# A change to a kernel

A Trainium2 kernel in raw Bass. Each change is traced through the code before it is run; then its result is given, and at the end why.

## The inputs

From the reference program:

~~~python
kernel_name = 'mk_xattn_ffn_d1_seqx_r4_502e00'
~~~

The reference program's inputs, by name, type and shape:

~~~text
x: float32 [2, 1024, 256]
ctx_1024: float32 [2, 154, 256]
mask_BxSxS2_bk0: bool [2, 1024, 154]
L0_xattn_W_attn: float32 [256, 512]
L0_ffn_gate_w: float32 [8, 256]
L0_ffn_w1: float32 [8, 256, 256]
L0_ffn_b1: float32 [8, 256]
L0_ffn_w2: float32 [8, 256, 256]
L0_ffn_b2: float32 [8, 256]
L0_ffn_w3: float32 [8, 256, 256]
L0_ffn_b3: float32 [8, 256]
L0_ffn_sw1: float32 [512, 256]
L0_ffn_sw2: float32 [512, 256]
L0_ffn_sw3: float32 [256, 512]
~~~

## The kernel

This version passes the check below. Parts that the changes do not touch are left out, as marked.

~~~python
from contextlib import ExitStack
import concourse.bass as bass
from concourse import mybir
F32 = mybir.dt.float32
F32R = mybir.dt.float32r
BF16 = mybir.dt.bfloat16
I32 = mybir.dt.int32
U8 = mybir.dt.uint8
ALU = mybir.AluOpType
ACT = mybir.ActivationFunctionType
X = mybir.AxisListType.X
P = 128
B, S, D = 2, 1024, 256
KEYS = 154
T = B * S
NT = T // P
TB = NT // B
DC = D // P
LATE = (12, 13, 14)
NOW = NT - len(LATE)
NE, TOP = 8, 2
H = 256
FI = 512
REGION = T + P
FILLER = NE * REGION
ROW = D + 4
NCONST = 17
MAXT = (T * TOP + NE * (P - 1)) // P
SKIP = 1 << 20
EPS = 1e-5
NEG = -3.0e38
def bass_xattn_moe(nc, x, enc_t, mask, w_ctx, w_dec, gate_t, sw12, sw3, w13, w2, bias, out):
    ctx = ExitStack()
    with ctx:
        def sb(name, shape, dt=F32):
            return ctx.enter_context(nc.sbuf_tensor(name, shape, dt))
        def bank(name):
            return ctx.enter_context(nc.psum_tensor(name, [P, 512], F32))
        def sem(name):
            return ctx.enter_context(nc.semaphore(name))
        sorted_rows = nc.dram_tensor("sorted_rows", [FILLER + P, ROW], F32, kind="Internal").ap()
        expert_out = nc.dram_tensor("expert_out", [TOP * T, D], F32, kind="Internal").ap()
        x_all = sb("x_all", [P, NT, D])
# ... lines 44 to 58 left out
        def att(t, e):
            return t[:, e, :, :].rearrange("p c n -> p (c n)")
# ... lines 61 to 66 left out
        ident = sb("ident", [P, P])
# ... lines 68 to 74 left out
        next_row = sb("next_row", [P, NE])
# ... lines 76 to 91 left out
        probs = sb("probs", [P, 2, D])
        psum_p = sb("psum_p", [P, 2])
        prcp = sb("prcp", [P, 2])
# ... lines 95 to 99 left out
        tanh_g = sb("tanh_g", [P, FI])
        gsil = sb("gsil", [P, FI])
        hid = sb("hid", [P, FI])
# ... lines 103 to 116 left out
        rank = sb("rank", [P, 2, NE])
# ... lines 118 to 147 left out
        psHT = bank("psHT")
        psS = bank("psS")
        psG = bank("psG")
        psU = bank("psU")
# ... lines 152 to 180 left out
        s_s, s_sm, s_nm, s_ex, s_rc, s_p = sem("scores"), sem("scores_masked"), sem("negmax_ready"), sem("exp_done"), sem("prcp_ready"), sem("probs_ready")
# ... lines 182 to 184 left out
        s_gl, s_lg = sem("gate_logits"), sem("logits_copied")
        s_g, s_th, s_gs = sem("ffn_g"), sem("tanh_done"), sem("gsil_ready")
        s_u, s_h = sem("ffn_u"), sem("hidden_ready")
        s_ht, s_hh, s_hl = sem("hT_psum"), sem("hT_hi_ready"), sem("hT_lo_ready")
        s_z, s_zd = sem("ffn_z"), sem("z_added")
        s_rt = sem("route_step")
        s_lc = sem("route_shifted")
        s_re = sem("route_exp")
        s_mem = sem("members_ready")
        s_rk = sem("ranks")
        s_rr = sem("ranks_read")
        s_wr = sem("weights_ready")
        s_pos = sem("pos_ready")
# ... lines 198 to 210 left out
        s_c = [sem(f"comb{k}_loaded") for k in range(3)]
        s_c1, s_c2 = sem("comb_first"), sem("comb_done")
# ... lines 213 to 215 left out
        def apart(engine, passed):
            engine.sem_inc(passed, 1)
        def fill(engine, experts):
            engine.wait_ge(s_tab, 1)
            for e in experts:
                r = engine.value_load(fill_i[0:1, e:e + 1], min_val=e * REGION, max_val=e * REGION + T)
                engine.dma_start(sorted_rows[bass.ds(r, P), :], fill_blk[:]).then_inc(s_fill, 16)
        def expert_of(engine, seen, i, u, before):
            key = (i if isinstance(i, int) else u) - before
            if key not in seen:
                seen[key] = engine.value_load(te_i[0:1, bass.ds(i - before, 1)], min_val=0, max_val=NE - 1)
            return seen[key]
        def past_int(i, n):
            return isinstance(i, int) and i >= n
        def past(i, n):
            return not isinstance(i, int) or i >= n
        def tile(t, i):
            if isinstance(i, int):
                return t[:, i, :]
            return t[:, bass.ds(i, 1), :].rearrange("p a d -> p (a d)")
        RSTEPS = 17
        NSET = 5
        wctx_hi = hT_hi[:, :, :].rearrange("p a b -> p (a b)").rearrange("p (c n) -> p c n", c=DC)
        wctx_lo = hT_lo[:, :, :].rearrange("p a b -> p (a b)").rearrange("p (c n) -> p c n", c=DC)
        def setup_parts(n):
            raw = stage[:, n % 2, :]
            if n == 0:
                r = raw[:, 0:B * DC * KEYS].rearrange("p (b c k) -> p b c k", b=B, c=DC)
                return [(r[:, b], encT_hi[:, b, :, 0:KEYS], encT_lo[:, b, :, 0:KEYS]) for b in range(B)]
            if n == 1:
                return [(raw[:, 0:512].rearrange("p (c n) -> p c n", c=DC), wctx_hi, wctx_lo),
                        (raw[:, 512:1024].rearrange("p (c n) -> p c n", c=DC), wdec_hi, wdec_lo)]
            if n < 4:
                return [(raw, sw12_hi[:, n - 2, :], sw12_lo[:, n - 2, :])]
            return [(raw, sw3_hi[:, :, :].rearrange("p c n -> p (c n)"), sw3_lo[:, :, :].rearrange("p c n -> p (c n)"))]
        def w13_raw():
            return stage[:, 1, :]
        def w2_raw():
            return stage[:, 0, 0:DC * D]
        def flat(t, e):
            return t[:, bass.ds(e, 1), :, :].rearrange("p a c n -> p (a c n)")
        def comb(c):
            return bias_all[:, :, :].rearrange("p e n -> p (e n)").rearrange("p (k s t d) -> p k s t d", k=3, s=TOP, t=4)[:, c % 3]
        w13_raw7 = [xn[:, :, :].rearrange("p a d -> p (a d)"), probs[:, :, :].rearrange("p a d -> p (a d)")]
        w2_raw7 = mask_words[:, 0:DC * D]
        @block.sync
        def _(sp):
            xv = x.rearrange("b (p t) d -> p b t d", t=TB)
            sp.dma_start(x_all[:, 0:2, :], xv[:, 0, 0:2, :]).then_inc(s_x[0], 16)
            sp.dma_start(stage[:, 0, 0:B * DC * KEYS].rearrange("p (b c k) -> p b c k", b=B, c=DC),
                         enc_t.rearrange("b (c p) k -> p b c k", p=P)).then_inc(s_ld[0], 16)
# ... lines 267 to 273 left out
            def load_w13(e):
                sp.dma_start(w13_raw().rearrange("p (c n) -> p c n", c=DC), w13.rearrange("e (c p) n -> p e c n", p=P)[:, bass.ds(e, 1)].rearrange("p a c n -> p (a c) n")).then_inc(s_ld[1], 16)
            def load_w2(e):
                sp.dma_start(w2_raw().rearrange("p (c n) -> p c n", c=DC), w2.rearrange("e (c p) n -> p e c n", p=P)[:, bass.ds(e, 1)].rearrange("p a c n -> p (a c) n")).then_inc(s_ld[0], 16)
# ... lines 278 to 301 left out
            def load_rows(j, k, reuse):
                if reuse is not None:
                    sp.wait_ge(s_ix, reuse)
                r = sp.value_load(trow_i[0:1, bass.ds(j, 1)], min_val=0, max_val=FILLER)
                sp.dma_start(rin[:, k, :], sorted_rows[bass.ds(r, P), :]).then_inc(s_rin[k], 16)
# ... lines 307 to 317 left out
            def load_comb(c):
                for s in range(TOP):
                    sp.dma_start(comb(c)[:, s], yv[:, s, c // 2, (c % 2) * 4:(c % 2) * 4 + 4, :]).then_inc(s_c[c % 3], 16)
# ... lines 321 to 325 left out
            for c in range(4):
                sp.wait_ge(s_c2, c + 1)
                sp.dma_start(ov[:, c // 2, (c % 2) * 4:(c % 2) * 4 + 4, :], x_all[:, 4 * c:4 * c + 4, :]).then_inc(s_out, 16)
            sp.wait_ge(s_out, 64)
        @block.tensor
        def _(pe):
            def three(o, lh, ll, rh, rl, start, stop):
                pe.matmul(o, lh, rh, start=start, stop=False)
                pe.matmul(o, lh, rl, start=False, stop=False)
                return pe.matmul(o, ll, rh, start=False, stop=stop)
            def enc_w():
                pe.wait_ge(s_pad, 2)
                for b in range(B):
                    for k in range(2):
                        o = [psG, psU][b][:, k * D:(k + 1) * D]
                        for c in range(DC):
                            ks = slice(k * P, (k + 1) * P)
                            mm = three(o, encT_hi[:, b, c, ks], encT_lo[:, b, c, ks], wctx_hi[:, c], wctx_lo[:, c], c == 0, c == DC - 1)
                    mm.then_inc(s_ew, 1)
            def transpose_xn(t, k):
                pe.wait_ge(s_xn, t + 1)
                for c in range(DC):
                    mm = pe.transpose(psX[:, c * P:(c + 1) * P], xn[:, k, c * P:(c + 1) * P], ident[:])
                mm.then_inc(s_t1, 1)
            def batch(t, b):
                if isinstance(b, int):
                    return t[:, b]
                return t[:, bass.ds(b, 1)].rearrange("p a c k -> p (a c) k")
            def step(i, u4, p, b, attn=True, norm=True, gate=True, ffn=True, last=True, nxt=True):
                u = u4 % 2
                n = NOW if past_int(i, NT + 1) else i - 1
                if attn:
                    pe.wait_ge(s_xl, i + 1)
                    if past(i, 1):
                        pe.wait_ge(s_sm, i)
                    if past(i, 4):
                        pe.wait_ge(s_zd, i - 3)
                    for c in range(DC):
                        mm = three(psS[:, 0:KEYS], xT_hi[:, c], xT_lo[:, c], batch(encT_hi, b)[:, c, 0:KEYS], batch(encT_lo, b)[:, c, 0:KEYS], c == 0, c == DC - 1)
# ... lines 365 to 381 left out
                if ffn:
                    if past(i, 3):
                        pe.wait_ge(s_gs, n - 1)
                    for c in range(DC):
                        mm = three(psG[:, :], x2T_hi[:, c], x2T_lo[:, c], sw12_hi[:, c, 0:FI], sw12_lo[:, c, 0:FI], c == 0, c == DC - 1)
                    mm.then_inc(s_g, 1)
                    if past(i, 3):
                        pe.wait_ge(s_h, n - 1)
                    for c in range(DC):
                        mm = three(psU[:, :], x2T_hi[:, c], x2T_lo[:, c], sw12_hi[:, c, FI:2 * FI], sw12_lo[:, c, FI:2 * FI], c == 0, c == DC - 1)
                    mm.then_inc(s_u, 1)
                if last:
                    pe.wait_ge(s_hl, NOW if past_int(i, NT + 2) else i - 2)
                    if attn:
                        pe.wait_ge(s_sm, i + 1)
# ... lines 397 to 399 left out
                if attn:
                    pe.wait_ge(s_p, i + 1)
                    for c in range(2):
                        mm = pe.transpose(psPT[:, c * P:(c + 1) * P], probs[:, u, c * P:(c + 1) * P], ident[:])
# ... lines 404 to 410 left out
                        mm = pe.transpose(psX2[:, c * P:(c + 1) * P], x2[:, c * P:(c + 1) * P], ident[:])
                    mm.then_inc(s_t2, 1)
                if nxt:
                    if u == 1 and past(i, 5):
                        pe.wait_ge(s_rr, p - 1)
                    transpose_xn(i + 1, 1 - u)
                if ffn:
                    pe.wait_ge(s_h, n)
                    for c in range(4):
                        mm = pe.transpose(psHT[:, c * P:(c + 1) * P], hid[:, c * P:(c + 1) * P], ident[:])
                    mm.then_inc(s_ht, 1)
                if attn:
                    pe.wait_ge(s_pl, i + 1)
                    if not past(i, 1):
                        pe.wait_ge(s_ewl, 2)
                    for c in range(2):
                        mm = three(psO[:, 0:D], pT_hi[:, c], pT_lo[:, c], batch(encW_hi, b)[:, c], batch(encW_lo, b)[:, c], False, c == 1)
                    mm.then_inc(s_o, 1)
            def ranks(n):
                pe.wait_ge(s_mem, n)
                m0, m1 = member[:, 0, :], member[:, 1, :]
                pe.matmul(psX[:, 256:264], earlier[:], m0, start=True, stop=True)
                pe.matmul(psX[:, 264:272], earlier[:], m1, start=True, stop=False)
                pe.matmul(psX[:, 264:272], ones[:], m0, start=False, stop=True)
                pe.matmul(psX[:, 272:280], ones[:], m0, start=True, stop=False)
                pe.matmul(psX[:, 272:280], ones[:], m1, start=False, stop=True).then_inc(s_rk, 1)
            pe.wait_ge(s_const, NCONST)
            transpose_xn(0, 0)
# ... lines 439 to 447 left out
            with pe.Fori(1, NT // 4 - 1) as q:
                for u in range(4):
                    step(4 * q + u, u, 2 * q + u // 2, q - 1)
            for i in range(12, NT):
                step(i, i % 4, i // 2, 1, ffn=i - 2 < LATE[0], last=i - 3 < LATE[0], nxt=i + 1 < NT)
            step(16, 0, 8, 1, attn=False, ffn=False, last=False, nxt=False)
            step(17, 1, 8, 1, attn=False, norm=False, last=False, nxt=False)
            ranks(NT // 2)
            step(18, 2, 9, 1, attn=False, norm=False, gate=False, ffn=False, nxt=False)
            pe.wait_ge(s_tab, 3)
            def estep(seen, i, u, q, new=True, up=True, down=True):
                if new:
                    k = u % 4
                    pe.wait_ge(s_rin[k], 16 * (q + 1))
                    if past(i, 1):
                        pe.wait_ge(s_el, i)
                    for c in range(DC):
                        mm = pe.transpose(psXe[:, c * P:(c + 1) * P], rin[:, k, c * P:(c + 1) * P], ident[:])
                    mm.then_inc(s_te, 1)
                elif up:
                    pe.wait_ge(s_el, i)
                if down:
                    pe.wait_ge(s_si, i - 2)
                    for c in range(DC):
                        mm = pe.transpose(psHe[:, c * P:(c + 1) * P], ehid[:, (u - 3) % 2, c * P:(c + 1) * P], ident[:])
                    mm.then_inc(s_the, 1)
                if up:
                    if isinstance(i, int) and i == 1:
                        pe.wait_ge(s_llo, 5)
                        apart(pe, s_pp)
                    k = (u - 1) % 2
                    e = expert_of(pe, seen, i, u, 1)
                    wh = w13_hi[:, bass.ds(e, 1)].rearrange("p a c n -> p (a c) n")
                    wl = w13_lo[:, bass.ds(e, 1)].rearrange("p a c n -> p (a c) n")
                    for c in range(DC):
                        mm = three(psUe[k][:, :], eT_hi[k][:, c], eT_lo[k][:, c], wh[:, c], wl[:, c], c == 0, c == DC - 1)
                    mm.then_inc(s_up, 1)
                if down:
                    k = (u - 3) % 2
                    e = expert_of(pe, seen, i, u, 3)
                    wh = w2_hi[:, bass.ds(e, 1)].rearrange("p a c n -> p (a c) n")
                    wl = w2_lo[:, bass.ds(e, 1)].rearrange("p a c n -> p (a c) n")
                    pe.wait_ge(s_hel, i - 2)
                    for c in range(DC):
                        mm = three(psYe[k][:, 0:D], ehT_hi[k][:, c], ehT_lo[k][:, c], wh[:, c], wl[:, c], c == 0, c == DC - 1)
                    mm.then_inc(s_dn, 1)
# ... lines 494 to 503 left out
            def late_x2T(j):
                if j > 0:
                    pe.wait_ge(s_x2l, NT + j)
                for c in range(DC):
                    mm = pe.transpose(psX2[:, c * P:(c + 1) * P], xn2[:, j, c * P:(c + 1) * P], ident[:])
                mm.then_inc(s_t2, 1)
            def late_first(j, ps, part, read, done):
                hi, lo = late_x[j]
                pe.wait_ge(s_x2l, NT + j + 1)
                if j > 0:
                    pe.wait_ge(read, NOW + j)
                for c in range(DC):
                    cols = slice(part * FI, (part + 1) * FI)
                    mm = three(ps[:, :], hi[:, c], lo[:, c], sw12_hi[:, c, cols], sw12_lo[:, c, cols], c == 0, c == DC - 1)
                mm.then_inc(done, 1)
            def late_g(j):
                late_first(j, psX, 0, s_th, s_g)
            def late_u(j):
                late_first(j, psPT, 1, s_h, s_u)
            def late_hT(j):
                pe.wait_ge(s_h, NOW + j + 1)
                for c in range(4):
                    mm = pe.transpose(psHT[:, c * P:(c + 1) * P], late_hid[j][:, c * P:(c + 1) * P], ident[:])
                mm.then_inc(s_ht, 1)
            def late_z(j):
                pe.wait_ge(s_hl, NOW + j + 1)
                pe.wait_ge(s_yb, MAXT)
                if j > 1:
                    pe.wait_ge(s_zd, NOW + j - 1)
                for c in range(4):
                    mm = three(late_ps_z[j][:, 0:D], hT_hi[:, c], hT_lo[:, c], sw3_hi[:, c], sw3_lo[:, c], c == 0, c == 3)
                mm.then_inc(s_z, 1)
# ... lines 536 to 557 left out
            def setup(n):
                act.wait_ge(s_ld[n % 2], [16, 32, 32, 48, 48][n])
                for raw, hi, _ in setup_parts(n):
                    mm = act.activation(hi, raw, ACT.Copy)
                mm.then_inc(s_shi, 1)
            def evac(done, t, out, ps, ready):
                act.wait_ge(done, t)
                act.activation(out, ps, ACT.Copy).then_inc(ready, 1)
            def evac_xT(t):
                evac(s_t1, t + 1, xT_hi[:, :, :], psX[:, 0:D].rearrange("p (c n) -> p c n", c=DC), s_xh)
            def evac_hT(n):
                evac(s_ht, n, hT_hi[:, :, :], psHT[:, :].rearrange("p (c n) -> p c n", c=4), s_hh)
            def step(i, u, p, attn=True, norm=True, ffn=True, nxt=True, hidden=True):
                n = NOW if past_int(i, NT + 1) else i - 1
                if attn:
                    act.wait_ge(s_nm, i + 1)
                    if past(i, 2):
                        act.wait_ge(s_tp, i - 1)
                    act.activation(probs[:, u, 0:KEYS], smk[:], ACT.Exp, bias=negmax[:, 0:1],
                                   accum_out=psum_p[:, u:u + 1]).then_inc(s_ex, 1)
                if attn and not past(i, 1):
                    for b in range(B):
                        act.wait_ge(s_ew, b + 1)
                        act.activation(encW_hi[:, b].rearrange("p c n -> p (c n)"), [psG, psU][b][:, :], ACT.Copy).then_inc(s_ewh, 1)
                if u == 1 and past(i, 3):
                    act.wait_ge(s_lc, p)
                    act.activation(ex[:, :, :], ex[:, :, :], ACT.Exp).then_inc(s_re, 1)
                if ffn:
                    act.wait_ge(s_g, n)
                    if past(i, 3):
                        act.wait_ge(s_gs, n - 1)
                    act.activation(tanh_g[:], psG[:, :], ACT.Tanh, scale=0.5).then_inc(s_th, 1)
                if attn:
                    evac(s_tp, i + 1, pT_hi[:, :, :], psPT[:, 0:256].rearrange("p (c n) -> p c n", c=2), s_ph)
                if norm:
                    evac(s_t2, i, x2T_hi[:, :, :], psX2[:, 0:D].rearrange("p (c n) -> p c n", c=DC), s_x2h)
                if nxt:
                    evac_xT(i + 1)
                if ffn and hidden:
                    evac_hT(n)
                if u == 0 and past(i, 4):
                    scale(p - 1, i % 4)
                if u == 1 and past(i, 3) and not past_int(i, 14):
                    split_hi(p - 1)
            def split_hi(e):
                for k, (wh, raw) in ((1, (w13_hi, w13_raw())), (0, (w2_hi, w2_raw()))):
                    act.wait_ge(s_ld[k], 16 * (e + 4))
                    act.activation(flat(wh, e), raw, ACT.Copy).then_inc(s_ehi, 1)
            def scale(n, slot):
                act.wait_ge(s_rt, RSTEPS * (n - 1) + 11)
                if past(n, 2):
                    for k in range(4):
                        act.wait_ge(s_sc[k], 16 * (n - 1))
                if not isinstance(n, int):
                    apart(act, s_pa)
                for t in range(2):
                    for c in range(TOP):
                        k = 2 * t + c
                        act.activation(rows[:, k, 0:D], tile(xn2, slot + t), ACT.Copy, scale=wgt[:, c, t:t + 1]).then_inc(s_row, 1)
# ... lines 617 to 647 left out
            def estep(i, u, q, new=True, up=True, down=True):
                if new:
                    k = u % 2
                    evac(s_te, i + 1, eT_hi[k][:, :, :], psXe[:, 0:D].rearrange("p (c n) -> p c n", c=DC), s_eh)
                if down:
                    k = (u - 3) % 2
                    evac(s_the, i - 2, ehT_hi[k], psHe[:, 0:H].rearrange("p (c n) -> p c n", c=DC), s_heh)
                if up:
                    act.wait_ge(s_ub, i)
                    act.activation(ehid[:, (u - 1) % 2, :], u13[(u - 1) % 4][:, 0:H], ACT.Silu).then_inc(s_si, 1)
# ... lines 658 to 664 left out
            def late_x2T(j):
                evac(s_t2, NT + j + 1, late_x[j][0][:, :, :], psX2[:, 0:D].rearrange("p (c n) -> p c n", c=DC), s_x2h)
            def late_silu(j):
                act.wait_ge(s_g, NOW + j + 1)
                if j < 2:
                    act.wait_ge(s_yo, MAXT - 2 + j)
                else:
                    act.wait_ge(s_h, NOW + j - 1)
                act.activation(late_sil[j], psX[:, :], ACT.Silu).then_inc(s_th, 1)
# ... lines 674 to 683 left out
        def _(v):
            for t in (encT_hi, encT_lo):
                v.memset(t.bitcast(F32)[:, :, :, KEYS:256], 0.0).then_inc(s_pad, 1)
            v.memset(probs[:, :, KEYS:256], 0.0).then_inc(s_pad, 1)
            def ln1_stats(a, b):
                for t in range(a, b):
                    v.bn_stats(st1[:, t % TB, :], x_all[:, t, :]).then_inc(s_bn1, 1)
                v.wait_ge(s_bn1, b)
                for t in range(a, b):
                    v.bn_aggr(mv1[:, t, :], st1[:, t % TB, :]).then_inc(s_mv1, 1)
            def ln1_apply(t, k):
                if past(t, 2):
                    v.wait_ge(s_t1, t - 1)
                m, r = ((mv1[:, t, 0:1], rstd1[:, t:t + 1]) if isinstance(t, int) else
                        (mv1[:, bass.ds(t, 1), 0:1].rearrange("p a b -> p (a b)"), rstd1[:, bass.ds(t, 1)]))
                v.tensor_scalar(xn[:, k, :], xt(t), m, r, ALU.subtract, ALU.mult).then_inc(s_xn, 1)
            def xt(t):
                return tile(x_all, t)
            def setup(n):
                v.wait_ge(s_shi, n + 1)
                for raw, hi, lo in setup_parts(n):
                    mm = v.tensor_tensor(lo, raw, hi.bitcast(F32), ALU.subtract)
                mm.then_inc(s_slo, 1)
            def lo(ready_hi, n, out, ps, hi, ready):
                v.wait_ge(ready_hi, n)
                v.tensor_tensor(out, ps, hi.bitcast(F32), ALU.subtract).then_inc(ready, 1)
            def lo_xT(t):
                lo(s_xh, t + 1, xT_lo[:, :, :], psX[:, 0:D].rearrange("p (c n) -> p c n", c=DC), xT_hi[:, :, :], s_xl)
            def lo_hT(n):
                lo(s_hh, n, hT_lo[:, :, :], psHT[:, :].rearrange("p (c n) -> p c n", c=4), hT_hi[:, :, :], s_hl)
            def add_z(t, n):
                v.wait_ge(s_z, n)
                v.scalar_tensor_tensor(out=xt(t), in0=psS[:, D:2 * D], scalar=0.5, in1=xt(t), op0=ALU.mult, op1=ALU.add).then_inc(s_zd, 1)
            def enc_w_lo():
                for b in range(B):
                    v.wait_ge(s_ewh, b + 1)
                    v.tensor_tensor(encW_lo[:, b].rearrange("p c n -> p (c n)"), [psG, psU][b][:, :],
                                    encW_hi[:, b].rearrange("p c n -> p (c n)").bitcast(F32), ALU.subtract).then_inc(s_ewl, 1)
            def step(i, u, p, attn=True, norm=True, gate=True, ffn=True, last=True, nxt=True):
                n = NOW if past_int(i, NT + 1) else i - 1
                begun = u == 1 and past(i, 3)
                later = u == 0 and past(i, 4)
                if norm:
                    v.wait_ge(s_o, i)
                    v.tensor_tensor(xt(i - 1), psO[:, 0:D], xt(i - 1), ALU.add).then_inc(s_x1, 1)
                    if later:
                        route(p - 1, 5)
# ... lines 731 to 743 left out
                if attn:
                    v.wait_ge(s_s, i + 1)
                    if past(i, 1):
                        v.wait_ge(s_ex, i)
                    v.scalar_tensor_tensor(out=smk[:], in0=mt(i), scalar=NEG, in1=psS[:, 0:KEYS], op0=ALU.mult, op1=ALU.add).then_inc(s_sm, 1)
                    if later:
                        route(p - 1, 7)
                    v.wait_ge(s_sm, i + 1)
                    v.tensor_reduce(negmax[:], smk[:], X, ALU.max, negate=True).then_inc(s_nm, 1)
                elif later:
                    route(p - 1, 7)
                if later:
                    route(p - 1, 8)
                if u == 1 and past(i, 5):
                    place(p - 1)
                if gate:
                    v.wait_ge(s_gl, i - 1)
                    v.tensor_copy(logit[:, u, :], psX2[:, D:D + NE]).then_inc(s_lg, 1)
                if begun:
                    route(p, 0)
                if norm:
                    v.wait_ge(s_rs2, i)
                    if u == 1 and past(i, 5):
                        v.wait_ge(s_row, 4 * (p - 1))
                    v.tensor_scalar(tile(xn2, (i - 1) % 4), xt(i - 1), mv2[:, 0:1], rstd2[:, 0:1], ALU.subtract, ALU.mult).then_inc(s_xn2, 1)
                if begun:
                    route(p, 1)
                if later:
                    route(p - 1, 9)
                if attn:
                    v.wait_ge(s_ex, i + 1)
                    v.reciprocal(prcp[:, u:u + 1], psum_p[:, u:u + 1]).then_inc(s_rc, 1)
                    if later:
                        route(p - 1, 10)
                    v.wait_ge(s_rc, i + 1)
                    v.tensor_scalar(probs[:, u, 0:KEYS], probs[:, u, 0:KEYS], prcp[:, u:u + 1], None, ALU.mult).then_inc(s_p, 1)
                elif later:
                    route(p - 1, 10)
                if later:
                    route(p - 1, 11)
                if attn and not past(i, 1):
                    v.wait_ge(s_x[1], 16)
                    ln1_stats(2, TB)
                    enc_w_lo()
                if nxt:
                    ln1_apply(i + 1, 1 - u)
                if later:
                    route(p - 1, 12)
                if ffn:
                    v.wait_ge(s_th, n)
                    v.scalar_tensor_tensor(out=gsil[:], in0=tanh_g[:], scalar=1.0, in1=psG[:, :], op0=ALU.add, op1=ALU.mult).then_inc(s_gs, 1)
                if begun:
                    route(p, 2)
                if later:
                    route(p - 1, 13)
                if ffn:
                    v.wait_ge(s_u, n)
                    v.wait_ge(s_gs, n)
                    if past(i, 3):
                        v.wait_ge(s_ht, n - 1)
                    v.tensor_tensor(hid[:], gsil[:], psU[:, :], ALU.mult).then_inc(s_h, 1)
                if begun:
                    route(p, 3)
                if later:
                    route(p - 1, 14)
                if last:
                    add_z(i - 3, i - 2)
# ... lines 811 to 822 left out
            def mt(t):
                return tile(mask_sb, t)
            def over_e(a):
                return a.unsqueeze(2).to_broadcast([P, 2, NE])
            def route(n, k):
                if k == 0:
                    v.wait_ge(s_lg, 2 * n)
                elif k == 1:
                    v.wait_ge(s_rt, RSTEPS * (n - 1) + 1)
                elif k == 2:
                    v.wait_ge(s_re, n)
                else:
                    v.wait_ge(s_rt, RSTEPS * (n - 1) + k - 1)
                if k == 5 and past(n, 2):
                    v.wait_ge(s_row, 4 * (n - 1))
                s = 0 if k < 11 else 1
                src = score if k < 11 else rest
                if k == 0:
                    v.tensor_reduce(rmax[:], logit[:, :, :], X, ALU.max).then_inc(s_rt, 1)
                elif k == 1:
                    v.tensor_tensor(ex[:, :, :], logit[:, :, :], over_e(rmax[:]), ALU.subtract).then_inc(s_lc, 1)
                elif k == 2:
                    v.tensor_reduce(rsum[:], ex[:, :, :], X, ALU.add).then_inc(s_rt, 1)
                elif k == 3:
                    v.reciprocal(rrcp[:], rsum[:]).then_inc(s_rt, 1)
                elif k == 4:
                    v.tensor_tensor(score[:, :, :], ex[:, :, :], over_e(rrcp[:]), ALU.mult).then_inc(s_rt, 1)
                elif k in (5, 11):
                    v.tensor_reduce(wgt[:, s, :], src[:, :, :], X, ALU.max).then_inc(s_rt, 1)
                elif k in (6, 12):
                    v.tensor_tensor(cand[:, :, :], src[:, :, :], over_e(wgt[:, s, :]), ALU.is_equal).then_inc(s_rt, 1)
                elif k in (7, 13):
                    v.tensor_tensor(cand[:, :, :], cand[:, :, :], desc[:, :, :], ALU.mult).then_inc(s_rt, 1)
                elif k in (8, 14):
                    v.tensor_reduce(first[:], cand[:, :, :], X, ALU.max).then_inc(s_rt, 1)
                elif k in (9, 15):
                    v.tensor_tensor(hot[:, s, :, :], cand[:, :, :], over_e(first[:]), ALU.is_equal).then_inc(s_rt, 1)
                elif k == 10:
                    v.scalar_tensor_tensor(out=rest[:, :, :], in0=hot[:, 0, :, :], scalar=-2.0, in1=score[:, :, :], op0=ALU.mult, op1=ALU.add).then_inc(s_rt, 1)
                elif k == 16:
                    v.tensor_tensor(member[:, :, :], hot[:, 0, :, :], hot[:, 1, :, :], ALU.add).then_inc(s_mem, 1)
            def place(n):
                base = RSTEPS * (n - 1) + 15
                v.wait_ge(s_rk, n)
                v.tensor_tensor(rank[:, :, :], psX[:, 256:272].rearrange("p (t e) -> p t e", t=2),
                                next_row[:, :].unsqueeze(1).to_broadcast([P, 2, NE]), ALU.add).then_inc(s_rt, 1)
                v.wait_ge(s_rt, base + 1)
                v.tensor_tensor(next_row[:, :], psX[:, 272:280], next_row[:, :], ALU.add).then_inc(s_rr, 1)
                v.tensor_tensor(rsel[:, :, :, :].rearrange("p s t e -> p s (t e)"), hot[:, :, :, :].rearrange("p s t e -> p s (t e)"),
                                rank[:, :, :].rearrange("p t e -> p (t e)").unsqueeze(1).to_broadcast([P, TOP, 2 * NE]), ALU.mult).then_inc(s_rt, 1)
                v.wait_ge(s_rt, base + 2)
                if past(n, 2):
                    for k in range(4):
                        v.wait_ge(s_sc[k], 16 * (n - 1))
                with nc.allow_low_precision(reason="one row number of each sum, under 2^24, is not 0: exact"):
                    v.tensor_reduce(pos_i[:, :, :], rsel[:, :, :, :], X, ALU.add).then_inc(s_pos, 1)
            v.wait_ge(s_x[0], 16)
            ln1_stats(0, 2)
# ... lines 881 to 903 left out
            with v.Fori(3, NT // 2 - 1) as p:
                for u in range(2):
                    step(2 * p + u, u, p)
            step(14, 0, 7, ffn=False)
            step(15, 1, 7, ffn=False, last=False, nxt=False)
            step(16, 0, 8, attn=False, ffn=False, last=False, nxt=False)
            step(17, 1, 8, attn=False, norm=False, last=False, nxt=False)
            for k in range(5, 17):
                route(NT // 2, k)
            place(NT // 2)
            done = [0]
            def chain(ins):
                done[0] += 1
                ins.then_inc(s_tb, 1)
                v.wait_ge(s_tb, done[0])
            v.wait_ge(s_rr, NT // 2)
            chain(v.tensor_tensor(cnt[:], next_row[0:1, :], base_row[:], ALU.subtract))
            v.tensor_copy(fill_i[:], next_row[0:1, :]).then_inc(s_tab, 1)
            chain(v.tensor_tensor(over[:, :, :], cnt[:].unsqueeze(2).to_broadcast([1, NE, NT]), m128[:, :, :], ALU.is_gt))
            chain(v.tensor_reduce(ntile[:], over[:, :, :], X, ALU.add))
            chain(v.tensor_tensor(cumx[:, :, :], ntile[:].unsqueeze(1).to_broadcast([1, NE, NE]), upto[:, :, :], ALU.mult))
            chain(v.tensor_reduce(cum[:], cumx[:, :, :], X, ALU.add))
            chain(v.tensor_tensor(ended, tile_no[:, :, :], cum[:].unsqueeze(1).to_broadcast([1, MAXT, NE]), ALU.is_ge))
            chain(v.tensor_reduce(te[:], ended, X, ALU.add))
            chain(v.tensor_tensor(ended, ended, ntile[:].unsqueeze(1).to_broadcast([1, MAXT, NE]), ALU.mult))
            chain(v.tensor_reduce(tstart[:], ended, X, ALU.add))
            chain(v.tensor_tensor(trow[:], tile_no[:, :, 0], tstart[:], ALU.subtract))
            chain(v.tensor_scalar(trow2[:], te[:], float(REGION), None, ALU.mult))
            chain(v.scalar_tensor_tensor(out=trow2[:], in0=trow[:], scalar=128.0, in1=trow2[:], op0=ALU.mult, op1=ALU.add))
            v.tensor_scalar(te_i[:], te[:], float(NE - 1), None, ALU.min).then_inc(s_tab, 1)
            v.tensor_scalar(trow_i[:], trow2[:], float(FILLER), None, ALU.min).then_inc(s_tab, 1)
            lo_hT(NOW)
            v.wait_ge(s_lhi, 1)
# ... lines 937 to 942 left out
            v.wait_ge(s_tab, 3)
            def estep(seen, i, u, q, new=True, up=True, down=True, dest=True):
                if dest:
                    k = (u - 2) % 4
                    if past(i, 6):
                        v.wait_ge(s_ys[k], 16 * (q - 1 if u < 2 else q))
                        if not isinstance(i, int):
                            apart(v, s_pv)
                    v.tensor_copy(dest_row[:, k:k + 1], rin[:, k, D:D + 1].bitcast(I32)).then_inc(s_ix, 1)
                if new:
                    k = u % 2
                    lo(s_eh, i + 1, eT_lo[k][:, :, :], psXe[:, 0:D].rearrange("p (c n) -> p c n", c=DC), eT_hi[k][:, :, :], s_el)
                if down:
                    k = (u - 3) % 2
                    lo(s_heh, i - 2, ehT_lo[k], psHe[:, 0:H].rearrange("p (c n) -> p c n", c=DC), ehT_hi[k], s_hel)
                if up:
                    e = expert_of(v, seen, i, u, 1)
                    v.wait_ge(s_up, i)
                    if past(i, 5):
                        v.wait_ge(s_yo, i - 4)
                    v.tensor_tensor(u13[(u - 1) % 4][:, 0:2 * H], psUe[(u - 1) % 2][:, :],
                                    bias_all[:, bass.ds(e, 1), 0:2 * H].rearrange("p a n -> p (a n)"), ALU.add).then_inc(s_ub, 1)
                if down:
                    e = expert_of(v, seen, i, u, 3)
                    v.wait_ge(s_dn, i - 2)
                    if past(i, 5) and not up:
                        v.wait_ge(s_yo, i - 4)
                    v.tensor_tensor(yb[:, (u - 3) % 2, :], psYe[(u - 3) % 2][:, 0:D],
                                    bias_all[:, bass.ds(e, 1), 2 * H:3 * H].rearrange("p a n -> p (a n)"), ALU.add).then_inc(s_yb, 1)
            seen = {}
            for i in range(8):
# ... lines 974 to 981 left out
            def late_lo(j):
                lo(s_x2h, NT + j + 1, late_x[j][1][:, :, :], psX2[:, 0:D].rearrange("p (c n) -> p c n", c=DC), late_x[j][0][:, :, :], s_x2l)
            def late_hidden(j):
                v.wait_ge(s_th, NOW + j + 1)
                v.wait_ge(s_u, NOW + j + 1)
                if j < 2:
                    v.wait_ge(s_yo, MAXT)
                else:
                    v.wait_ge(s_ht, NOW + j - 1)
                v.tensor_tensor(late_hid[j], late_sil[j], psPT[:, :], ALU.mult).then_inc(s_h, 1)
            def late_add_z(j):
                v.wait_ge(s_z, NOW + j + 1)
                v.tensor_tensor(xt(LATE[j]), late_ps_z[j][:, 0:D], xt(LATE[j]), ALU.add).then_inc(s_zd, 1)
            def combine(c):
                v.wait_ge(s_c[c % 3], 32 if c < 3 else 64)
                v.tensor_tensor(x_all[:, 4 * c:4 * c + 4, :], x_all[:, 4 * c:4 * c + 4, :], comb(c)[:, 0], ALU.add).then_inc(s_c1, 1)
                v.wait_ge(s_c1, c + 1)
                v.tensor_tensor(x_all[:, 4 * c:4 * c + 4, :], x_all[:, 4 * c:4 * c + 4, :], comb(c)[:, 1], ALU.add).then_inc(s_c2, 1)
            late_lo(0)
            late_lo(1)
            late_hidden(0)
            late_lo(2)
            lo_hT(NOW + 1)
            late_hidden(1)
            late_add_z(0)
            lo_hT(NOW + 2)
            combine(0)
            late_hidden(2)
            late_add_z(1)
            lo_hT(NOW + 3)
            combine(1)
            combine(2)
            late_add_z(2)
            v.wait_ge(s_zd, NT)
            combine(3)
        @block.gpsimd
        def _(g):
            made = [0]
            def make(ins):
                made[0] += 1
                return ins.then_inc(s_const, 1)
# ... lines 1023 to 1041 left out
            def rstd1_of(a, b, n):
                g.wait_ge(s_mv1, b)
                g.tensor_scalar(ve1[:, a:b], mv1[:, a:b, 1], EPS, None, ALU.add).then_inc(s_ve1, 1)
                g.wait_ge(s_ve1, n)
                g.tensor_tensor(rstd1[:, a:b], ve1[:, a:b], nhalf[:, 0:1].to_broadcast([P, b - a]), ALU.pow).then_inc(s_rs1, 1)
            def rstd2_of(n):
                g.wait_ge(s_mv2, n)
                if not isinstance(n, int):
                    apart(g, s_pg)
                g.tensor_scalar(ve2[:], mv2[:, 1:2], EPS, None, ALU.add).then_inc(s_ve2, 1)
                g.wait_ge(s_ve2, n)
                g.tensor_tensor(rstd2[:], ve2[:], nhalf[:], ALU.pow).then_inc(s_rs2, 1)
            def step(i, u, p, norm=True):
                if norm:
                    rstd2_of(i)
                if u == 0 and past(i, 4):
                    if not past_int(i, 15):
                        split_lo(p - 2)
                    dests(p - 1, i - 4)
                if u == 1 and past(i, 5):
                    scatter(p - 1)
            def dests(n, t):
                if past(n, 2):
                    for k in range(4):
                        g.wait_ge(s_sc[k], 16 * (n - 1))
                    apart(g, s_pg)
                d = dest_i[:, t:t + 2, :] if isinstance(t, int) else dest_i[:, bass.ds(t, 2), :]
                g.tensor_copy(rows[:, :, D].bitcast(I32), d.rearrange("p a s -> p (a s)")).then_inc(s_dst, 1)
# ... lines 1070 to 1082 left out
            def split_lo(e):
                for k, (wh, wl, raw) in enumerate(((w13_hi, w13_lo, w13_raw()), (w2_hi, w2_lo, w2_raw()))):
                    g.wait_ge(s_ehi, 2 * e + 1 + k)
                    g.tensor_tensor(flat(wl, e), raw, flat(wh, e).bitcast(F32), ALU.subtract).then_inc(s_elo, 1)
# ... lines 1087 to 1104 left out
            def ytail(j, k, n, s):
                g.wait_ge(s_yb, n)
                if s is not None:
                    g.wait_ge(s_ys[k], s)
                g.tensor_tensor(yout[k], yb[:, k % 2, :], u13[k][:, H:2 * H], ALU.mult).then_inc(s_yo, 1)
                g.wait_ge(s_yo, n)
                apart(g, s_pg)
                g.indirect_dma_start(out=expert_out, out_offset=bass.IndirectOffsetOnAxis(ap=dest_row[:, k:k + 1], axis=0),
                                     in_=yout[k], in_offset=None, bounds_check=TOP * T - 1, oob_is_err=False).then_inc(s_ys[k], 16)
            for j in range(4):
                ytail(j, j, j + 1, None)
            with g.Fori(1, 9) as q:
                for k in range(4):
                    ytail(None, k, 4 * q + k + 1, 16 * q)
            for j in range(36, MAXT):
                ytail(j, j % 4, j + 1, 16 * (j // 4))
def kernel(x, ctx_1024, mask_BxSxS2_bk0, L0_xattn_W_attn, L0_ffn_gate_w, L0_ffn_w1, L0_ffn_b1,
           L0_ffn_w2, L0_ffn_b2, L0_ffn_w3, L0_ffn_b3, L0_ffn_sw1, L0_ffn_sw2, L0_ffn_sw3):
    import concourse.bacc as bacc
    import numpy as np
    from concourse.bass_utils import run_bass_kernel_spmd
    w_attn = np.asarray(L0_xattn_W_attn)
    laid = {
        "x": np.asarray(x),
        "enc_t": np.asarray(ctx_1024).transpose(0, 2, 1),
        "mask": np.asarray(mask_BxSxS2_bk0),
        "w_ctx": w_attn[:, :D].T,
        "w_dec": w_attn[:, D:].T,
        "gate_t": np.asarray(L0_ffn_gate_w).T,
        "sw12": np.concatenate([np.asarray(L0_ffn_sw1).T, np.asarray(L0_ffn_sw2).T], axis=1),
        "sw3": np.asarray(L0_ffn_sw3).T,
        "w13": np.concatenate([np.asarray(L0_ffn_w1).transpose(0, 2, 1), np.asarray(L0_ffn_w3).transpose(0, 2, 1)], axis=2),
        "w2": np.asarray(L0_ffn_w2).transpose(0, 2, 1),
        "bias": np.concatenate([np.asarray(L0_ffn_b1), np.asarray(L0_ffn_b3), np.asarray(L0_ffn_b2)], axis=1),
    }
    nc = bacc.Bacc("TRN2", target_bir_lowering=False, num_devices=1)
    arrays = {name: np.ascontiguousarray(a) for name, a in laid.items()}
    args = [nc.dram_tensor(name, a.shape, mybir.dt.from_np(a.dtype), kind="ExternalInput").ap() for name, a in arrays.items()]
    args.append(nc.dram_tensor("out", (B, S, D), F32, kind="ExternalOutput").ap())
    bass_xattn_moe(nc, *args)
    r = run_bass_kernel_spmd(nc, [arrays], core_ids=[0])
    return r.results[0]["out"]
~~~

## The check

Each version is built for the chip and then run in the instruction-level simulator with its race detector on. The run must end, and the outputs must be finite and agree with the reference within bounds. A version can fail by a data race, a semaphore race, a deadlock, NaN or inf, wrong values, a read of memory that it has not written, or a refusal by the build. The simulator fills memory that was never written with NaN and refuses most reads of bytes that still belong to an earlier tile.

## Change 1, to the kernel above

~~~diff
--- before.py
+++ after.py
@@ -351,7 +351,12 @@
                 if isinstance(b, int):
                     return t[:, b]
                 return t[:, bass.ds(b, 1)].rearrange("p a c k -> p (a c) k")
-            def step(i, u4, p, b, attn=True, norm=True, gate=True, ffn=True, last=True, nxt=True):
+            def transpose_hidden(n):
+                pe.wait_ge(s_h, n)
+                for c in range(4):
+                    mm = pe.transpose(psHT[:, c * P:(c + 1) * P], hid[:, c * P:(c + 1) * P], ident[:])
+                mm.then_inc(s_ht, 1)
+            def step(i, u4, p, b, attn=True, norm=True, gate=True, ffn=True, last=True, nxt=True, hidden=True):
                 u = u4 % 2
                 n = NOW if past_int(i, NT + 1) else i - 1
                 if attn:
@@ -414,11 +419,8 @@
                     if u == 1 and past(i, 5):
                         pe.wait_ge(s_rr, p - 1)
                     transpose_xn(i + 1, 1 - u)
-                if ffn:
-                    pe.wait_ge(s_h, n)
-                    for c in range(4):
-                        mm = pe.transpose(psHT[:, c * P:(c + 1) * P], hid[:, c * P:(c + 1) * P], ident[:])
-                    mm.then_inc(s_ht, 1)
+                if ffn and hidden:
+                    transpose_hidden(n)
                 if attn:
                     pe.wait_ge(s_pl, i + 1)
                     if not past(i, 1):
@@ -451,8 +453,9 @@
             for i in range(12, NT):
                 step(i, i % 4, i // 2, 1, ffn=i - 2 < LATE[0], last=i - 3 < LATE[0], nxt=i + 1 < NT)
             step(16, 0, 8, 1, attn=False, ffn=False, last=False, nxt=False)
-            step(17, 1, 8, 1, attn=False, norm=False, last=False, nxt=False)
+            step(17, 1, 8, 1, attn=False, norm=False, last=False, nxt=False, hidden=False)
             ranks(NT // 2)
+            transpose_hidden(NOW)
             step(18, 2, 9, 1, attn=False, norm=False, gate=False, ffn=False, nxt=False)
             pe.wait_ge(s_tab, 3)
             def estep(seen, i, u, q, new=True, up=True, down=True):
@@ -714,13 +717,22 @@
             def add_z(t, n):
                 v.wait_ge(s_z, n)
                 v.scalar_tensor_tensor(out=xt(t), in0=psS[:, D:2 * D], scalar=0.5, in1=xt(t), op0=ALU.mult, op1=ALU.add).then_inc(s_zd, 1)
+            def gated(n):
+                v.wait_ge(s_th, n)
+                v.scalar_tensor_tensor(out=gsil[:], in0=tanh_g[:], scalar=1.0, in1=psG[:, :], op0=ALU.add, op1=ALU.mult).then_inc(s_gs, 1)
+            def hidden(n):
+                v.wait_ge(s_u, n)
+                v.wait_ge(s_gs, n)
+                if past(n, 2):
+                    v.wait_ge(s_ht, n - 1)
+                v.tensor_tensor(hid[:], gsil[:], psU[:, :], ALU.mult).then_inc(s_h, 1)
             def enc_w_lo():
                 for b in range(B):
                     v.wait_ge(s_ewh, b + 1)
                     v.tensor_tensor(encW_lo[:, b].rearrange("p c n -> p (c n)"), [psG, psU][b][:, :],
                                     encW_hi[:, b].rearrange("p c n -> p (c n)").bitcast(F32), ALU.subtract).then_inc(s_ewl, 1)
             def step(i, u, p, attn=True, norm=True, gate=True, ffn=True, last=True, nxt=True):
-                n = NOW if past_int(i, NT + 1) else i - 1
+                n = i - 1
                 begun = u == 1 and past(i, 3)
                 later = u == 0 and past(i, 4)
                 if norm:
@@ -754,31 +766,33 @@
                     route(p - 1, 7)
                 if later:
                     route(p - 1, 8)
-                if u == 1 and past(i, 5):
-                    place(p - 1)
                 if gate:
                     v.wait_ge(s_gl, i - 1)
                     v.tensor_copy(logit[:, u, :], psX2[:, D:D + NE]).then_inc(s_lg, 1)
                 if begun:
                     route(p, 0)
+                if attn:
+                    v.wait_ge(s_ex, i + 1)
+                    v.reciprocal(prcp[:, u:u + 1], psum_p[:, u:u + 1]).then_inc(s_rc, 1)
+                    if begun:
+                        route(p, 1)
+                    if later:
+                        route(p - 1, 9)
+                    v.wait_ge(s_rc, i + 1)
+                    v.tensor_scalar(probs[:, u, 0:KEYS], probs[:, u, 0:KEYS], prcp[:, u:u + 1], None, ALU.mult).then_inc(s_p, 1)
+                elif begun:
+                    route(p, 1)
+                elif later:
+                    route(p - 1, 9)
+                if later:
+                    route(p - 1, 10)
                 if norm:
                     v.wait_ge(s_rs2, i)
                     if u == 1 and past(i, 5):
                         v.wait_ge(s_row, 4 * (p - 1))
                     v.tensor_scalar(tile(xn2, (i - 1) % 4), xt(i - 1), mv2[:, 0:1], rstd2[:, 0:1], ALU.subtract, ALU.mult).then_inc(s_xn2, 1)
-                if begun:
-                    route(p, 1)
-                if later:
-                    route(p - 1, 9)
-                if attn:
-                    v.wait_ge(s_ex, i + 1)
-                    v.reciprocal(prcp[:, u:u + 1], psum_p[:, u:u + 1]).then_inc(s_rc, 1)
-                    if later:
-                        route(p - 1, 10)
-                    v.wait_ge(s_rc, i + 1)
-                    v.tensor_scalar(probs[:, u, 0:KEYS], probs[:, u, 0:KEYS], prcp[:, u:u + 1], None, ALU.mult).then_inc(s_p, 1)
-                elif later:
-                    route(p - 1, 10)
+                if u == 1 and past(i, 5):
+                    place(p - 1)
                 if later:
                     route(p - 1, 11)
                 if attn and not past(i, 1):
@@ -790,18 +804,13 @@
                 if later:
                     route(p - 1, 12)
                 if ffn:
-                    v.wait_ge(s_th, n)
-                    v.scalar_tensor_tensor(out=gsil[:], in0=tanh_g[:], scalar=1.0, in1=psG[:, :], op0=ALU.add, op1=ALU.mult).then_inc(s_gs, 1)
+                    gated(n)
                 if begun:
                     route(p, 2)
                 if later:
                     route(p - 1, 13)
                 if ffn:
-                    v.wait_ge(s_u, n)
-                    v.wait_ge(s_gs, n)
-                    if past(i, 3):
-                        v.wait_ge(s_ht, n - 1)
-                    v.tensor_tensor(hid[:], gsil[:], psU[:, :], ALU.mult).then_inc(s_h, 1)
+                    hidden(n)
                 if begun:
                     route(p, 3)
                 if later:
@@ -907,7 +916,7 @@
             step(14, 0, 7, ffn=False)
             step(15, 1, 7, ffn=False, last=False, nxt=False)
             step(16, 0, 8, attn=False, ffn=False, last=False, nxt=False)
-            step(17, 1, 8, attn=False, norm=False, last=False, nxt=False)
+            step(17, 1, 8, attn=False, norm=False, ffn=False, last=False, nxt=False)
             for k in range(5, 17):
                 route(NT // 2, k)
             place(NT // 2)
@@ -920,8 +929,10 @@
             chain(v.tensor_tensor(cnt[:], next_row[0:1, :], base_row[:], ALU.subtract))
             v.tensor_copy(fill_i[:], next_row[0:1, :]).then_inc(s_tab, 1)
             chain(v.tensor_tensor(over[:, :, :], cnt[:].unsqueeze(2).to_broadcast([1, NE, NT]), m128[:, :, :], ALU.is_gt))
+            gated(NOW)
             chain(v.tensor_reduce(ntile[:], over[:, :, :], X, ALU.add))
             chain(v.tensor_tensor(cumx[:, :, :], ntile[:].unsqueeze(1).to_broadcast([1, NE, NE]), upto[:, :, :], ALU.mult))
+            hidden(NOW)
             chain(v.tensor_reduce(cum[:], cumx[:, :, :], X, ALU.add))
             chain(v.tensor_tensor(ended, tile_no[:, :, :], cum[:].unsqueeze(1).to_broadcast([1, MAXT, NE]), ALU.is_ge))
             chain(v.tensor_reduce(te[:], ended, X, ALU.add))
@@ -993,8 +1004,9 @@
                 v.wait_ge(s_z, NOW + j + 1)
                 v.tensor_tensor(xt(LATE[j]), late_ps_z[j][:, 0:D], xt(LATE[j]), ALU.add).then_inc(s_zd, 1)
             def combine(c):
-                v.wait_ge(s_c[c % 3], 32 if c < 3 else 64)
-                v.tensor_tensor(x_all[:, 4 * c:4 * c + 4, :], x_all[:, 4 * c:4 * c + 4, :], comb(c)[:, 0], ALU.add).then_inc(s_c1, 1)
+                if c == 3:
+                    v.wait_ge(s_c[c % 3], 64)
+                    v.tensor_tensor(x_all[:, 4 * c:4 * c + 4, :], x_all[:, 4 * c:4 * c + 4, :], comb(c)[:, 0], ALU.add).then_inc(s_c1, 1)
                 v.wait_ge(s_c1, c + 1)
                 v.tensor_tensor(x_all[:, 4 * c:4 * c + 4, :], x_all[:, 4 * c:4 * c + 4, :], comb(c)[:, 1], ALU.add).then_inc(s_c2, 1)
             late_lo(0)
@@ -1005,13 +1017,13 @@
             late_hidden(1)
             late_add_z(0)
             lo_hT(NOW + 2)
+            late_hidden(2)
             combine(0)
-            late_hidden(2)
             late_add_z(1)
             lo_hT(NOW + 3)
             combine(1)
+            late_add_z(2)
             combine(2)
-            late_add_z(2)
             v.wait_ge(s_zd, NT)
             combine(3)
         @block.gpsimd
@@ -1118,6 +1130,10 @@
                     ytail(None, k, 4 * q + k + 1, 16 * q)
             for j in range(36, MAXT):
                 ytail(j, j % 4, j + 1, 16 * (j // 4))
+            g.wait_ge(s_zd, NOW)
+            for c in range(3):
+                g.wait_ge(s_c[c % 3], 32)
+                g.tensor_tensor(x_all[:, 4 * c:4 * c + 4, :], x_all[:, 4 * c:4 * c + 4, :], comb(c)[:, 0], ALU.add).then_inc(s_c1, 1)
 def kernel(x, ctx_1024, mask_BxSxS2_bk0, L0_xattn_W_attn, L0_ffn_gate_w, L0_ffn_w1, L0_ffn_b1,
            L0_ffn_w2, L0_ffn_b2, L0_ffn_w3, L0_ffn_b3, L0_ffn_sw1, L0_ffn_sw2, L0_ffn_sw3):
     import concourse.bacc as bacc
~~~

### Trace

1. The hunks, in order.
   - PE: `transpose_hidden(n)` is factored out (`hid` to psHT, `s_h`, `s_ht`). `step` gains `hidden`, step 17 passes False, and `transpose_hidden(NOW)` follows `ranks(NT // 2)`.
   - V: `gated(n)` and `hidden(n)` are factored out, and `n` becomes `i - 1`.
   - V `step`: `place(p - 1)` leaves its place before the gate copy. The reciprocal and probs scaling (`s_rc`, `s_p`), with `route(p, 1)`, `route(p - 1, 9)` and `route(p - 1, 10)`, move ahead of the xn2 write, and `place` now follows xn2.
   - V step 17 gets `ffn=False`; `gated(NOW)` and `hidden(NOW)` go between the table `chain` calls.
   - V `combine`: the first add remains for c == 3 only. `late_hidden(2)` moves ahead of `combine(0)`, and `late_add_z(2)` ahead of `combine(2)`.
   - GpSimd: after `ytail`, a wait on `s_zd` and three adds into `x_all`, each incrementing `s_c1`.

2. PE tail. NOW = 16 - 3 = 13. PE step 17 issues psG and psU and increments `s_g` and `s_u` to 13. It then runs `ranks(8)`, which waits `s_mem` 8. V gives that in `route(8, 16)`, before `place(8)` waits `s_rk` 8. Afterwards V reaches `gated(13)` (`s_th` 13 from the ACT tanh) and `hidden(13)` (`s_u` 13, `s_gs` 13, `s_ht` 12). PE's `transpose_hidden(13)` waits `s_h` 13 after ranks, so this stretch by itself has no cycle. PE step 18 still waits `s_hl` 13 before using the transposed values. Whether `hid` shares bytes with another buffer is in left-out lines and is not judged.

3. `gated` and `hidden` counts. The old condition `past(i, 3)` with n = i - 1 is `past(n, 2)`. At i = 3, n = 2: both wait `s_ht` 1. At i = 13, n = 12: both wait `s_ht` 11. The RAW on `gsil` keeps its `s_gs` wait. The value of `n` differs only at i = 17, where the printed ffn work is now off. This closes for the printed lines.

4. V step, probs moved ahead of xn2. The scaling waits `s_ex` i+1 and `s_rc` i+1, the same as before. The xn2 write keeps `s_rs2` i and `s_row` 4(p-1). At i = 5, p = 2 the latter is `s_row` 4, from `scale(1)`, which waits `s_rt` 11. That is reached in pair 1's route steps at i = 4, so this move alone blocks nothing.

5. V step, order of `place` against `route`. Every printed increment of `s_rt` is on V. `route` increments it for k = 0 and k = 2 to 15; k = 1 goes to `s_lc` and k = 16 to `s_mem`. That is 15 per pair. `place` adds two, the rank add and the rsel product. 15 + 2 = 17 = `RSTEPS`. The constant `base = RSTEPS * (n - 1) + 15` in `place` agrees: for n = 1 it is 15, the count just before `place(1)`.

6. First trips by hand, old order.
   - i = 3, p = 1: `route(1, 0)` brings `s_rt` to 1, and `route(1, 1)` waits `RSTEPS * 0 + 1` = 1. k = 2, 3 and 4 follow, giving 4. There is no `place`, since i is under 5.
   - i = 4 runs pair 1's remaining route steps: `s_rt` 15.
   - i = 5, p = 2: `place(1)` takes it to 17, `route(2, 0)` to 18, and `route(2, 1)` waits 17 * 1 + 1 = 18. The wait is met.

7. The same trips in the new order. Trips i = 3 and i = 4 are unchanged in count, since `place` is not called there. At i = 5, `s_rt` is 15. Is the order of `place(1)` and pair 2 still what the counts assume? The new code reads:
   - gate copy, then `if begun: route(p, 0)`. Its wait is `s_lg` 4, and its increment takes `s_rt` to 16.
   - `if attn:` the reciprocal, then `if begun: route(p, 1)`. Its wait is `v.wait_ge(s_rt, RSTEPS * (n - 1) + 1)` with n = 2, which is 18.
   - only after that come the probs scaling, xn2 and `place(p - 1)`, which would supply the missing two increments.

   16 is below 18, and both missing increments stand behind this wait in V's own instruction stream. Could another engine raise `s_rt`? The printed ACT use is a wait in `scale`. The 15 + 2 count already fills `RSTEPS` exactly with V's own increments, so the passing code leaves room for no other. The left-out V lines can hold only the route steps not printed (k = 6, 15, 16 and k = 4), which belong to pair 1 and are already in the 15. V stops at i = 5 for ever.

8. Does any branch avoid it? At i = 5 attention is on in any reading: `nxt` and later tiles need it, and the printed V steps have it through 15. Had attn been off, `elif begun: route(p, 1)` also comes before `place`. A middle trip shows the same: p = 4, i = 9 would enter with 17*2 + 15 = 49, `route(4, 0)` makes 50, and the wait is 17*3 + 1 = 52. The last printed one, p = 8, i = 17, would enter at 17*6 + 15 = 117, make 118 and wait 120. The shortage is always two.

9. What waits behind V: PE cannot get `s_p` 6 and stops at its probs transpose for tile 5. ACT and GpSimd run out of V's signals soon after. The hang does not depend on DMA timing.

10. The combine part, briefly. GpSimd waits `s_zd` 13, so tiles 0 to 11 and 15 have been added. Its writes cover tiles 0 to 11, while `late_add_z` touches 12 to 14, disjoint. V's second add waits `s_c1` c+1, behind GpSimd's own `s_c` 32 wait, so the comb rows have landed for V too. V increments `s_c1` only after waiting for 3, so the two incrementing engines are ordered. The operands are all SBUF, legal for GpSimd. The left-out guard of `load_comb(3)` cannot be read. The Trainium skill's "GPSIMD Engine Reference" says consecutive Pool instructions do not order the Q7 cores, but these adds keep each partition on its own core.

11. `late_hidden(2)` before `combine(0)`: its waits are `s_th` 16, `s_u` 16 and `s_ht` 14. In the printed lines `combine` signals only `s_c1` and `s_c2`, for which printed PE and ACT lines never wait. No cycle is seen, though it would be reached only past step 7.

12. Weighing. The late-tail and combine moves close on printed lines apart from unseen aliases. The `s_rt` shortage at i = 5 is met first and is certain on every schedule: V waits for 18 with 16 reached, and the two increments sit after the wait on the same engine. The forecast is a deadlock.

Verdict before the run: it deadlocks (chance of passing: 3 in 100).

### Result

The version deadlocked.

~~~text
DeadlockException: Deadlock detected!
simulate(): machine quiescent with 12 timeline(s) still parked — deadlock:
  Core 0: DVE waits for an instruction of its own.
  The program has branches, so an instruction said to be still to come may never run.
  Core 0: DVE is stuck at I-3140 (TensorTensor, kernel.py:852): route_step (Sem160) is 16 and must be >= 18. DVE I-3147 (TensorTensor, kernel.py:876) would add 1, but comes 4 instructions after this wait, on the same engine; 68 more instructions would add to it.
  Core 0: ACT is stuck at I-2498 (Activation, kernel.py:587): route_shifted (Sem161) is 1 and must be >= 2. DVE I-3140 (TensorTensor, kernel.py:852) would add 1, but DVE is stuck at it; 3 more instructions would add to it.
  Core 0: PL is stuck at I-4376 (EventSemaphore, just before kernel.py:1093): pos_ready (Sem167) is 0 and must be >= 1. DVE I-3152 (TensorReduce, kernel.py:887) would add 1, but comes 7 instructions after I-3140, where DVE is stuck; 4 more instructions would add to it.
  Core 0: PE is
~~~

## Trying a fix

Step 7 found this: DVE's route_step is 16 and must be >= 18, the wait before `route(2, 1)`, ahead of `place(1)`. Repair the numbering, keeping the order: `route(n, 1)` needs two less from pair 2, `base` one more, except in the last `place`.

~~~diff
--- before.py
+++ after.py
@@ -838,5 +838,5 @@
                     v.wait_ge(s_lg, 2 * n)
                 elif k == 1:
-                    v.wait_ge(s_rt, RSTEPS * (n - 1) + 1)
+                    v.wait_ge(s_rt, RSTEPS * (n - 1) + 1 - (2 if past(n, 2) else 0))
                 elif k == 2:
                     v.wait_ge(s_re, n)
@@ -872,5 +872,5 @@
                     v.tensor_tensor(member[:, :, :], hot[:, 0, :, :], hot[:, 1, :, :], ALU.add).then_inc(s_mem, 1)
             def place(n):
-                base = RSTEPS * (n - 1) + 15
+                base = RSTEPS * (n - 1) + (15 if past_int(n, NT // 2) else 16)
                 v.wait_ge(s_rk, n)
                 v.tensor_tensor(rank[:, :, :], psX[:, 256:272].rearrange("p (t e) -> p t e", t=2),
~~~

At i = 5 `route(2, 0)` gives 16, which the wait now asks; `place(1)` then waits for 17 and 18, its own two increments. At i = 17 the numbers are 118, then 119 and 120; `place(8)` keeps 134 plus one and two. Totals per pair stay 17, so later route waits and `scale` hold. The main risk is a second fault in the late tail or in left-out waits and aliases, never reached before. Chance of passing: 77 in 100.

The patched version passed the check.

The run confirms the renumbered waits and, in the simulator, the late-tail and combine hunks behind the old stop; no run tested those hunks alone, and the patched version was not run on a chip. It cures the fault: each wait asks for counts issued before it, and no order is added. It gives up no part of the change, but the two offsets now depend on where `place` stands.

## Why change 1 failed

A wait may count only increments that can happen before it. Vector takes its instructions in strict FIFO order, as the Trainium skill says of VectorE's queue, so an increment behind a wait on that engine cannot release it. Before the change, `place(p - 1)` stood ahead of `route(p, 0)`, so the shared numbering of `s_rt` matched the order of issue. A chip would hang too (not run).

The trace in hindsight. The forecast was right, and step 7 decided it. Steps 5, 6 and 8 recount correctly.

Step 7 inferred what the left-out Vector lines hold. It slips in counting k = 16 in the 15: `route(n, 16)` increments `s_mem`, as step 5 says. The shortage of two is not touched by this. Step 9's PE stop at `s_p` 6 rests on partly left-out steps. The message confirms the count and the ACT and Pool stalls, but breaks off at PE. Steps 2, 10 and 11 cover code past the stop, which the failing run did not reach. The patched version keeps those changes and passed in the simulator, so the open doubts there are settled only for the checker. No second fault was named.

To carry over. When a block is moved past waits on a step counter it also increments, recount that counter at the first trip where both run and at the last. Check that every increment which a wait needs from its own in-order engine is issued before the wait.
